# A change to a kernel

A Trainium2 kernel in raw Bass. Each change is traced through the code before it is run; then its result is given, and at the end why.

## The inputs

The reference program's inputs, by name, type and shape:

~~~text
x: float32 [8, 128, 512]
ctx_4096: float32 [8, 128, 512]
fside_Bx32xSxS2_0: float32 [8, 32, 128, 128]
mask_BxSxS2_bk0: bool [8, 128, 128]
L0_attn_up_w: float32 [128, 512]
L0_attn_gate_w: float32 [128, 512]
L0_attn_local_point: float32 [128]
L0_attn_local_approx_output: float32 [512, 128]
L0_attn_fuse_weight: float32 [512, 128, 6]
L0_attn_discount_factor: float32 [6]
L0_attn_ffn_gate_w: float32 [1248, 512]
L0_attn_ffn_up_w: float32 [1248, 512]
L0_attn_ffn_down_w: float32 [512, 1248]
L0_xattn_Wq: float32 [512, 4096]
L0_xattn_Wk: float32 [512, 4096]
L0_xattn_Wv: float32 [512, 4096]
L0_xattn_Wo: float32 [4096, 512]
L0_ffn_W_org: float32 [512, 512]
L0_ffn_lora_down: float32 [8, 512, 64]
L0_ffn_lora_up: float32 [8, 64, 512]
L0_ffn_lora_keys: float32 [8, 128]
L0_ffn_Wq: float32 [128, 512]
L1_attn_qkv_w: float32 [12288, 512]
L1_attn_out_w: float32 [512, 4096]
L1_attn_gate_w: float32 [4096, 512]
L1_attn_norm_w: float32 [4096]
L1_xattn_Wq: float32 [512, 512]
L1_xattn_Wk: float32 [512, 128]
L1_xattn_Wv: float32 [512, 128]
L1_xattn_Wo: float32 [512, 512]
L1_ffn_weight_q3: int8 [8192, 12]
L1_ffn_weight_norm: float32 [8192, 1]
L1_ffn_bias: float32 [512]
~~~

## The kernel

This version passes the check below. Parts that the changes do not touch are left out, as marked.

~~~python
import numpy as np
import concourse.bass as bass
from concourse import mybir
from contextlib import ExitStack
FP32 = mybir.dt.float32
F32R = mybir.dt.float32r
I32 = mybir.dt.int32
U8 = mybir.dt.uint8
ACT = mybir.ActivationFunctionType
ALU = mybir.AluOpType
AX = mybir.AxisListType
P = 128
B, S, D = 8, 128, 512
T = B * S
KC = D // P
# ... lines 16 to 21 left out
HG = 16
E, R = 8, 64
# ... lines 24 to 36 left out
L1A_EVENTS = ["C11q", "C21q", "R4", "C22q", "R5", "C12q", "C11k", "R6", "C21k", "R7",
              "C22k", "C12k", "R0", "R1", "R2", "R3"]
L1A_FIRST = ["R0", "R1", "R2", "R3", "C11q", "C21q", "C22q", "C12q", "C11k", "C21k", "C22k", "C12k"]
L1A_FILLS = ["P1q", "P2q", "P6q", "P7q", "P4q", "P5q", "R4", "P3q", "P1k", "R5", "P2k", "P6k", "R6", "P7k", "P4k",
             "R7", "P5k", "P3k", "P1g", "P2g", "P6g", "R0", "P7g", "R1", "P4g", "R2", "P5g", "R3", "P3g"]
L1A_FILLS_FIRST = ["R0", "R1", "R2", "R3", "P1q", "P2q", "P6q", "P7q", "P4q", "P5q", "P3q", "P1k", "P2k", "P6k",
                   "P7k", "P4k", "P5k", "P3k", "P1g", "P2g", "P6g", "P7g", "P4g", "P5g", "P3g"]
L1A_FILLS_LAST = ["R4", "R5", "R6", "R7"]
def halves(engine, groups, half, tail=True):
# ... lines 46 to 70 left out
SLOT = dict(
    taylor=[0] * 5,
    ffn=[1, 1, 1],
    l0x={3: 1, 4: 1, 0: 1 + FG, 1: 1 + FG},
    l0f={2: 1 + FG, 3: 1 + HG, 4: 1 + HG, 0: 1 + FG + HG, 1: 1 + FG + HG},
    l0f_up=2 + FG,
    l1a={3: 2 + HG, 4: 2 + HG, 0: 2 + FG + HG, 1: 2 + FG + HG, 2: 3 + FG},
# ... lines 78 to 81 left out
def build(nc, a):
    ctx = ExitStack()
    with ctx:
        def sb(name, shape, dt=FP32):
            return ctx.enter_context(nc.sbuf_tensor(name, shape, dt))
        def psum(name):
            return ctx.enter_context(nc.psum_tensor(name, [P, 512], FP32))
        def sem(name):
            return ctx.enter_context(nc.semaphore(name))
# ... lines 91 to 95 left out
        with ExitStack() as shared:
            QB = shared.enter_context(nc.sbuf_tensor("keys_second", [P, 2, 512], FP32))
            SH = shared.enter_context(nc.sbuf_tensor("sums_hi", [P, 768], F32R))
            SL = shared.enter_context(nc.sbuf_tensor("sums_lo", [P, 768], F32R))
# ... lines 100 to 109 left out
        with ExitStack() as shared:
            shared.enter_context(nc.sbuf_tensor("tokens_below", [P, 4, 2, 512], F32R))
            TL = shared.enter_context(nc.sbuf_tensor("tokens_lo", [P, 4, 2, 512], F32R))
        CH = sb("ctx_hi", [P, KC, T], F32R)
        with ExitStack() as shared:
            CR = shared.enter_context(nc.sbuf_tensor("ctx_again", [P, KC, T], FP32))
        CL = sb("ctx_lo", [P, KC, T], F32R)
        NA = 4096
        with ExitStack() as shared:
            QK = shared.enter_context(nc.sbuf_tensor("queries_keys", [P, 4, 512], FP32))
            VT = shared.enter_context(nc.sbuf_tensor("values", [P, HB, 256], FP32))
# ... lines 121 to 189 left out
        tp = psum("tp")
# ... lines 191 to 201 left out
        ln_stat, ln_aggr, ln_var, ln_std, ln_rstd, ln_x = (sem(n) for n in
            ("ln_stat", "ln_aggr", "ln_var", "ln_std", "ln_rstd", "ln_x"))
# ... lines 204 to 216 left out
        la_ssq = sem("la_ssq")
        y_zero, la_sg, la_gt, la_sqa, la_gfhi, la_gflo = (
            sem(n) for n in ("y_zero", "la_sg", "la_gt", "la_sqa", "la_gfhi", "la_gflo"))
        la_fm, la_gs, la_gw, la_v5 = (sem(n) for n in ("la_fm", "la_gs", "la_gw", "la_v5"))
        fb_full, fb_done = ([sem(f"{n}{b}") for b in range(3)] for n in ("fb_full", "fb_done"))
        la_bf, la_t, la_thi, la_tlo = sem("la_bf"), sem("la_t"), sem("la_thi"), sem("la_tlo")
        wa_s3, wa_hi, wa_ready, ws_add = ({s: sem(f"{n}{s}") for s in (3, 4, 1)} for n in
                                          ("wa_s3", "wa_hi", "wa_ready", "ws_add"))
        x_saved, x_back, c2_in, c2_hi, c2_ready = (sem(n) for n in ("x_saved", "x_back", "c2_in", "c2_hi", "c2_ready"))
# ... lines 226 to 231 left out
        def f32(ap):
            return ap.bitcast(FP32)
# ... lines 234 to 247 left out
        def event(i, name):
            if i is None:
                return L1A_FIRST.index(name)
            if isinstance(i, int) and i == HG - 1:
                return 12 + 16 * (HG - 1) + int(name[1]) - 4
            return i * 16 + (12 + L1A_EVENTS.index(name))
# ... lines 254 to 264 left out
        def filled_after(i, name):
# ... lines 266 to 268 left out
            if n >= 3:
                return event(i, order[n - 3]) if order[n - 3][0] == "R" else None
# ... lines 271 to 282 left out
        def parity(i, name):
            return event(0 if i is not None and not isinstance(i, int) else i, name) % 2
# ... lines 285 to 321 left out
        def _(sp):
            def load(s, k, src):
                if not isinstance(k, int) or k > 0:
                    sp.wait_ge(w_ready[s], k)
                sp.dma_start(RAW[:, s, :], src).then_inc(w_in[s], 16)
            def load_ctx(c):
                if c >= 2:
                    sp.wait_ge(c_ready, c - 1)
                sp.dma_start(FSF[:, (c % 2) * T:(c % 2 + 1) * T], a["ctx_t"][c]).then_inc(c_in[c % 2], 16)
            def load_x(n):
                sp.dma_start(X[:, n * HB:(n + 1) * HB, :],
                             a["x"][n * HB:(n + 1) * HB].rearrange("b p d -> p b d")).then_inc(x_in[n], 16)
            sp.dma_start(IDN[:], a["identity"]).then_inc(identity_in, 16)
# ... lines 335 to 337 left out
            for dst, name in zip(CONSTS, CONSTS_IN):
                sp.dma_start(dst, a[name]).then_inc(consts_in, 16)
            for s in range(1, NSLOT):
                load(s, 0, a["taylor_w"][s])
            sp.dma_start(MI[:], a["mask"]).then_inc(mask_in, 16)
# ... lines 343 to 348 left out
            def load_sides(i):
                for hf in range(2):
                    sp.wait_ge(sx_nm, i * B + (hf + 1) * HB)
                    src = a["side"][i, hf] if isinstance(i, int) else a["side"][bass.ds(i, 1), hf].rearrange("a p n -> (a p) n")
                    sp.dma_start(FS[:, hf].rearrange("p b h s -> p (b h s)"), src).then_inc(fs_in[hf], 16)
            sp.wait_ge(ta_lo, 2 * TAYLOR)
# ... lines 355 to 358 left out
            with sp.Fori(1, FG) as i:
# ... lines 360 to 363 left out
            sp.wait_ge(c_ready, KC)
            load(2, SLOT["l0f"][2], a["l0f_w"][0])
            with sp.Fori(0, HG - 1) as i:
# ... lines 367 to 381 left out
            def load_decay(i):
                sp.wait_ge(sc_done, i * B + 2 + SC["l1a"])
                src = a["decay"][i] if isinstance(i, int) else a["decay"][bass.ds(i, 1)].rearrange("a p n -> (a p) n")
                sp.dma_start(DT[:], src).then_inc(dt_in, 16)
            def rows_of(t, at):
                return t[at].rearrange("b p d -> p b d")
            for n in (0, 1, 3):
                load_l1a(0, n)
            for hf in range(2):
                at = slice(hf * HB, (hf + 1) * HB)
                sp.wait_ge(x_done, OU["l0f"] + (hf + 1) * HB)
                sp.dma_start(rows_of(a["out"], at), X[:, at, :]).then_inc(x_saved, 16)
            load_l1a(0, 2)
            load_l1a(0, 4)
            load_decay(0)
            for n in range(5):
                load_l1a(1, n)
            with sp.Fori(0, HG - 2) as i:
                load_l1a(i + 2, 0)
                load_decay(i + 1)
                for n in range(1, 5):
                    load_l1a(i + 2, n)
            load(3, SLOT["l1x"][3], a["l1x_w"][0])
            load_decay(HG - 1)
# ... lines 406 to 412 stand in the diff
            sp.wait_ge(x_saved, 32)
            sp.dma_start(X[:, 0:6, :], rows_of(a["out"], slice(0, 6))).then_inc(x_back, 16)
            load(2, SLOT["l1x"][2], a["l1x_w"][4])
            sp.wait_ge(la_gt, HG * B)
            sp.dma_start(X[:, 6:8, :], rows_of(a["out"], slice(6, 8))).then_inc(x_back, 16)
            load(3, SLOT["l1x_o"], a["l1x_w"][NSLOT])
            for b in range(B):
                sp.wait_ge(x_done, OU["l1f"] + b + 1)
                sp.dma_start(a["out"][b], X[:, b, :]).then_inc(out_done, 16)
            sp.wait_ge(out_done, 16 * B)
        @block.gpsimd
        def _(pool):
            def hold(*waits):
                for s, v in waits:
                    pool.wait_ge(s, v)
                pool.sem_inc(passed, 1)
            def split_lo(s, k):
                pool.wait_ge(w_hi[s], k + 1)
                pool.tensor_tensor(WL[:, s, :], RAW[:, s, :], f32(WH[:, s, :]), ALU.subtract).then_inc(w_ready[s], 1)
            def split(s, k, free=None):
                pool.wait_ge(w_in[s], k * 16 + 16)
                hold(*([free] if free else []))
                pool.tensor_tensor(WH[:, s, :], RAW[:, s, :], ONE[:].broadcast_to((P, PIECE)), ALU.mult).then_inc(w_hi[s], 1)
                pool.wait_ge(w_hi[s], k + 1)
                pool.tensor_tensor(WL[:, s, :], RAW[:, s, :], f32(WH[:, s, :]), ALU.subtract).then_inc(w_ready[s], 1)
            def split_ctx():
                for c in range(KC):
                    src = FSF[:, (c % 2) * T:(c % 2 + 1) * T]
                    pool.wait_ge(c_in[c % 2], 16 * (c // 2 + 1))
                    pool.tensor_tensor(CH[:, c, :], src, ONE[:].broadcast_to((P, T)), ALU.mult).then_inc(c_hi, 1)
                    pool.wait_ge(c_hi, c + 1)
                    pool.tensor_tensor(CL[:, c, :], src, f32(CH[:, c, :]), ALU.subtract).then_inc(c_ready, 1)
            pool.wait_ge(consts_in, 16 * len(CONSTS))
            pool.wait_ge(ln_x, B)
            for s in range(1, NSLOT):
                split(s, 0)
            split(0, SLOT["ffn"][0], (pj_full, PJ["taylor"] + 4))
            for s in range(1, 3):
                split(s, SLOT["ffn"][s], (ta_used, TAYLOR - 1 + 2 * s))
            split(3, SLOT["l0x"][3], (ta_used, 2 * (TAYLOR - 1)))
            split(4, SLOT["l0x"][4], (ou_full, OU["taylor"] + B))
            with pool.Fori(1, FG) as i:
                split(0, i + SLOT["ffn"][0], (pj_full, i * 8 + (PJ["ffn"] - 1)))
                split(1, i + SLOT["ffn"][1], (pj_full, i * 8 + PJ["ffn"]))
                split(2, i + SLOT["ffn"][2], (ou_full, i * B + OU["ffn"]))
# ... lines 458 to 464 left out
            pool.wait_ge(ln_x, 2 * B)
            split(0, SLOT["l0x"][0], (pj_full, PJ["l0x"]))
            pool.wait_ge(m_ready, 1)
            add_masks(0)
            split(1, SLOT["l0x"][1])
            split(2, SLOT["l0f"][2], (ou_full, OU["l0x"]))
# ... lines 471 to 480 left out
            pool.wait_ge(ln_x, 3 * B)
# ... lines 482 to 488 left out
            def third_sum(s, p):
                pool.wait_ge(w_in[s], (p + SLOT["l1a"][s]) * 16 + 16)
                pool.tensor_tensor(place(WW, s, 3), place(RAW, s, 0), place(RAW, s, 3), ALU.subtract).then_inc(wa_s3[s], 1)
            def whole_lo(s, p):
                pool.wait_ge(wa_hi[s], p * 2 + 2)
                pool.tensor_tensor(WL[:, s, 0:768], RAW[:, s, 0:768], f32(WH[:, s, 0:768]), ALU.subtract).then_inc(ws_add[s], 1)
                pool.tensor_tensor(place(WL, s, 3), place(WW, s, 3), f32(place(WH, s, 3)), ALU.subtract).then_inc(wa_ready[s], 1)
            def other_sums(s, p):
                pool.wait_ge(ws_add[s], p * 4 + 1)
                pool.tensor_tensor(place(RAW, s, 2), place(RAW, s, 3), place(RAW, s, 2), ALU.add).then_inc(ws_add[s], 1)
                pool.wait_ge(ws_add[s], p * 4 + 2)
                pool.tensor_tensor(place(RAW, s, 0), place(RAW, s, 2), place(RAW, s, 0), ALU.subtract).then_inc(ws_add[s], 1)
                pool.wait_ge(ws_add[s], p * 4 + 3)
                pool.tensor_tensor(place(RAW, s, 1), place(RAW, s, 1), place(RAW, s, 0), ALU.subtract).then_inc(ws_add[s], 1)
            def sums_lo(s, p):
                pool.wait_ge(w_hi[s], p + (SLOT["l1a"][s] + 1))
                pool.tensor_tensor(SL[:], RAW[:, s, 0:768], f32(SH[:]), ALU.subtract).then_inc(w_ready[s], 1)
            def next_weights(s, p, before):
                pool.wait_ge(la_v5, before * 3 + (QKG[s] + 1))
                third_sum(s, p)
                whole_lo(s, p)
                other_sums(s, p)
            def first_weights(s):
                third_sum(s, 0)
                whole_hi(s, 0)
                whole_lo(s, 0)
                other_sums(s, 0)
            pool.wait_ge(pj_full, PJ["l0f"] + B)
            first_weights(3)
            pool.wait_ge(pj_full, PJ["l0f"] + 2 * B)
# ... lines 519 to 530 stand in the diff
            with pool.Fori(0, HG - 2) as i:
                sums_lo(3, i + 1)
                next_weights(1, i + 1, i)
                sums_lo(4, i + 1)
                split_lo(0, i + (SLOT["l1a"][0] + 1))
                sums_lo(1, i + 1)
                next_weights(3, i + 2, i + 1)
                next_weights(4, i + 2, i + 1)
                split_lo(2, i + (SLOT["l1a"][2] + 1))
            sums_lo(3, HG - 1)
            next_weights(1, HG - 1, HG - 2)
            sums_lo(4, HG - 1)
            split_lo(0, SLOT["l1a"][0] + HG - 1)
            sums_lo(1, HG - 1)
            split_lo(2, SLOT["l1a"][2] + HG - 1)
            def ctx_lo_again(c):
                pool.wait_ge(c2_hi, c + 1)
                pool.tensor_tensor(CL[:, c, :], CR[:, c, :], f32(CH[:, c, :]), ALU.subtract).then_inc(c2_ready, 1)
            def both_heads(hf):
                at = slice(hf * HB, (hf + 1) * HB)
                pool.wait_ge(la_sqa, (HG - 1) * B + (hf + 1) * HB + 2)
                pool.tensor_tensor(SQ[:, at, 0:S], SQ[:, at, 0:S], SQ[:, at, S:2 * S], ALU.add).then_inc(la_ssq, 1)
            for c in range(2):
# ... lines 554 to 601 left out
        def _(pe):
# ... lines 603 to 615 left out
            def turn(l, batches):
                for b in batches:
                    n = PJ[f"ln{l}"] + b
                    pe.wait_ge(ln_x, B * l + b + 1)
# ... lines 620 to 623 left out
            def turn_rows(l, batches):
                for b in batches:
                    pe.wait_ge(ln_x, B * l + b + 1)
# ... lines 627 to 639 left out
            XT, C, W, A = (XTH, XTL), (CH, CL), (WH, WL), (AH, AL)
# ... lines 641 to 653 left out
            for hf in range(2):
                for b in range(hf * HB, (hf + 1) * HB):
                    n, bank = fill0(LN0_FILL[b])
                    pe.wait_ge(ln_x, b + 1)
# ... lines 658 to 868 left out
            def bank_of(i, name):
# ... lines 870 to 873 left out
                if e is not None:
                    pe.wait_ge(la_fm, e + 1)
# ... lines 876 to 881 left out
            def value_row(i, n):
                out = bank_of(i, f"R{n}")[:, 0:256]
                for c in range(KC):
                    last = mm3(out, rows(XT, n)(c), wcols(0, 0, 256, 256)(c), c == 0, c == KC - 1)
                last.then_inc(full(i, f"R{n}")[0], 1)
            def scores_l1a(i, hf, free):
                pe.wait_ge(*free)
                pe.wait_ge(sc_done, i * B + (SC["l1a"] + hf * HB + 2))
                for j in range(HB):
                    at = slice(j * S, (j + 1) * S)
                    for h in range(2):
                        last = pe.matmul(score(j)[:, h * S:(h + 1) * S], head_half(1, h, hf)[:, at], head_half(0, h, hf)[:, at],
                                         start=True, stop=True)
                    last.then_inc(sc_full, 1)
            def weighted(i, hf, n, ev):
                t = i * B + (hf * HB + n)
                pe.wait_ge(la_fm, ev + 1)
                pe.wait_ge(sc_done, t + (SC["l1a"] + 3))
                pe.wait_ge(pv_done, t + (PV["l1a"] + 1))
                v = part(PR, 4 + n) if hf else VT[:, n, :]
                for h in range(2):
                    last = pe.matmul(pv[:, h * S:(h + 1) * S], v[:, h * S:(h + 1) * S],
                                     part(PR, n)[:, h * S:(h + 1) * S], start=True, stop=True)
                last.then_inc(pv_full, 1)
# ... lines 906 to 916 left out
            def l1a_even(p, i):
                old = i is not None
                V = lambda n: weighted(i, 1, n, event(i, f"R{4 + n}")) if old else None
                O = lambda n: output_l1a(i, 1, n) if old else None
                R = lambda n: value_row(i, n) if old else None
# ... lines 922 to 927 left out
                seventh(i, "P6g", 1, p)
                O(1)
                V(2)
                scores_l1a(p, 0, (la_fm, event(i, "C21k") + 1))
                if old:
                    ready(0, p + SLOT["l1a"][0])
                R(0)
                O(2)
                V(3)
                seventh(i, "P7g", 1, p)
                R(1)
                O(3)
                seventh(i, "P4g", 1, p)
                R(2)
                seventh(i, "P5g", 1, p)
                R(3)
                seventh(i, "P3g", 1, p)
            def l1a_odd(i, p):
                values = i * 16 + 11
                new = p is not None
                V = lambda n: weighted(i, 0, n, i * 16 + (8 + n))
                O = lambda n: output_l1a(i, 0, n)
# ... lines 950 to 955 stand in the diff
                O(0)
                V(1)
                scores_l1a(i, 1, (la_fm, values + 1))
                q("P6")
                O(1)
                V(2)
                q("P7")
                q("P4")
                O(2)
                V(3)
                q("P5")
                R(4)
                O(3)
                q("P3")
                k("P1")
                R(5)
                k("P2")
                k("P6")
                R(6)
                k("P7")
                k("P4")
                R(7)
# ... lines 978 to 981 left out
            value_row(None, 0)
            turn_rows(3, (4, 5))
            value_row(None, 1)
            value_row(None, 2)
            turn_rows(3, (6, 7))
            value_row(None, 3)
# ... lines 988 to 990 left out
            for n, name in enumerate(("P6q", "P7q", "P4q", "P5q")):
                pe.wait_ge(la_tlo, n + 1)
                seventh(None, name, 3, 0)
            seventh(None, "P3q", 3, 0)
            for name in ("P1k", "P2k", "P6k", "P7k", "P4k", "P5k"):
                seventh(None, name, 4, 0)
            l1a_even(0, None)
            with pe.Fori(0, HG - 1) as i:
                l1a_odd(i, i + 1)
                l1a_even(i + 1, i)
            l1a_odd(HG - 1, None)
            def values_turned(hf):
                project(nth(PJ["l1xv"], 0, 0, hf), wcols(0, 0), wide(C, hf))
            def keys(hf, m):
                bank = key_banks[hf][m]
                for c in range(KC):
                    last = mm3(bank[:], wcols(3, m)(c), wide(C, hf)(c), c == 0, c == KC - 1)
                if m == 1:
                    last.then_inc(kr_full, 1)
            def sums(hf):
                pe.wait_ge(la_ssq, hf + 1)
                if hf:
                    pe.wait_ge(la_v, 1)
                for b in range(hf * HB, (hf + 1) * HB):
                    last = pe.matmul(tp[:, b:b + 1], SQ[:, b, 0:S], ONE[:], start=True, stop=True)
# ... lines 1016 to 1025 stand in the diff
            pe.wait_ge(fb_done[1], fill(HG - 1, "R5")[2])
            pe.wait_ge(la_fm, event(HG - 1, "R7") + 1)
            values_turned(0)
            tail("O", 0)
            tail("V", 1)
            values_turned(1)
            tail("O", 1)
            tail("V", 2)
            ready(3, SLOT["l1x"][3])
            pe.wait_ge(sc_done, 2 + SC["l1x"])
            keys(0, 0)
            tail("O", 2)
            tail("V", 3)
            keys(0, 1)
            tail("O", 3)
            sums(1)
            for f in range(2):
                n, bank = nth(PJ["l1xv"], 0, 0, 2 + f)
                pj_free(n)
                for b in range(HB):
                    last = pe.transpose(pj[bank][:, b * S:(b + 1) * S], TY[2 + f][:, b * S:(b + 1) * S], IDN[:])
                last.then_inc(pj_full, 1)
            pe.wait_ge(pv_done, PV["l1a"] + HG * B + 1)
# ... lines 1049 to 1098 left out
            def values(n):
# ... lines 1100 to 1155 left out
            for n in range(NG):
# ... lines 1157 to 1160 left out
                if n:
                    values(n - 1)
# ... lines 1163 to 1181 left out
            values(NG - 1)
# ... lines 1183 to 1191 left out
        def _(act):
            def hi(fill, dst, src, scale=1.0):
                act.wait_ge(pj_full, fill[0] + 1)
                act.activation(dst, src, ACT.Copy, scale=scale).then_inc(pj_hi, 1)
# ... lines 1196 to 1205 left out
            def rows_hi(l, batches):
                for b in batches:
                    act.wait_ge(lt_full, LT[l] + b + 1)
                    act.activation(XTH[:, :, b * S:(b + 1) * S], sc[b % 2][:].rearrange("p (c s) -> p c s", c=KC),
                                   ACT.Copy).then_inc(lt_hi, 1)
# ... lines 1211 to 1214 left out
            def weight_hi(s, k):
                act.wait_ge(w_in[s], k * 16 + 16)
                act.wait_ge(w_hi[s], k)
                act.activation(WH[:, s, :], RAW[:, s, :], ACT.Copy).then_inc(w_hi[s], 1)
# ... lines 1219 to 1224 left out
            act.activation(WH[:, 0, :], RAW[:, 0, :], ACT.Copy).then_inc(w_hi[0], 1)
# ... lines 1226 to 1230 left out
            for hf in range(2):
                for m in range(TAYLOR):
# ... lines 1233 to 1235 left out
                    act.activation(grp(AH, m), TY[3 * (m % 2)], ACT.Copy,
                                   scale=CE[:, m - 1:m] if m else 1.0).then_inc(ta_hi, 1)
            def ffn_half(now, before):
                for kind, f in FFN_STEPS:
                    if kind == "F" and now:
# ... lines 1241 to 1247 left out
                        else:
# ... lines 1249 to 1251 left out
                            act.activation(grp(AH, 2 * hf + j), HF[j], ACT.Copy).then_inc(ff_hi, 1)
            halves(act, FG, ffn_half, tail=False)
            half_deviation(1, 0)
            rows_hi(1, range(HB))
            half_deviation(1, 1)
            act.wait_ge(pj_done, PJ["l0x"])
            def l0x_half(now, before):
                for kind, n in L0X_STEPS:
                    l0x_step(now, before, kind, n)
                    if not before and kind == "F" and n in (1, 2):
                        rows_hi(1, (2 * n + 2, 2 * n + 3))
            def l0x_step(now, before, kind, n):
                if now if kind in "FS" else before:
# ... lines 1265 to 1275 left out
                    if kind == "F":
# ... lines 1277 to 1279 left out
                        if n < 4:
                            act.activation(QK[:, n, :], bank[:], ACT.Copy, scale=S ** -0.5 if n < 2 else 1.0).then_inc(pj_done, 1)
                        else:
                            act.activation(VT[:, n - 4, :], bank[:, 0:256], ACT.Copy).then_inc(pj_done, 1)
# ... lines 1284 to 1295 left out
                    elif kind == "T":
                        act.wait_ge(tp_full, t + 1)
                        act.activation(TA[:, n % 2, :], turned_probs(n), ACT.Copy).then_inc(tp_done, 1)
                    else:
                        act.wait_ge(pv_full, t + 1)
                        act.wait_ge(ou_full, t + OU["l0x"])
                        act.activation(tile_b(AH), pv[:, 0:256], ACT.Copy).then_inc(ct_hi, 1)
# ... lines 1303 to 1309 left out
            rows_hi(2, (0, 1))
# ... lines 1311 to 1314 left out
            rows_hi(2, (2,))
            l0x_tail("V", 3)
            rows_hi(2, (3,))
            l0x_tail("O", 3)
            half_deviation(2, 1)
            rows_hi(2, range(HB, B))
# ... lines 1321 to 1325 left out
            for hf in range(2):
                for e in range(KC):
                    n, bank = nth(PJ["l0f"], 0, 0, B + hf * 4 + e)
                    act.wait_ge(pj_done, n + 1)
                    act.activation(grp(AH, 4 * hf + e), TY[bank], ACT.Copy).then_inc(lf_hi, 1)
            half_deviation(3, 0)
            rows_hi(3, range(HB))
            half_deviation(3, 1)
            def opened(s, p):
                act.wait_ge(wa_s3[s], p + 1)
                act.activation(WH[:, s, 0:768], RAW[:, s, 0:768], ACT.Copy).then_inc(wa_hi[s], 1)
                act.activation(place(WH, s, 3), place(WW, s, 3), ACT.Copy).then_inc(wa_hi[s], 1)
            def sums_hi(s, p, before=None):
# ... lines 1339 to 1341 left out
                act.activation(SH[:], RAW[:, s, 0:768], ACT.Copy).then_inc(w_hi[s], 1)
            def first_out(i, name, u):
# ... lines 1344 to 1347 left out
                act.activation(P7[:], value_bank[b][:], ACT.Copy).then_inc(fb_done[b], 1)
            def sigmoid(i, name, src, wait):
                e = event(i, name)
                if not isinstance(e, int) or e >= 2:
                    act.wait_ge(la_fm, e - 1)
# ... lines 1353 to 1357 left out
            def row_value(i, n):
                sigmoid(i, f"R{n}", value_bank[fill(i, f"R{n}")[0]][:, 0:256], full(i, f"R{n}"))
            def gate(i, p, n):
                g = target("g", n)
                act.wait_ge(*taken(i, SUM_OF[n] + "g"))
                act.activation(g, g, ACT.Sigmoid).then_inc(la_gs, 1)
                k = ["11", "21", "22", "12"].index(n)
                act.wait_ge(la_gs, p * 4 + (k + 1))
                act.wait_ge(dt_in, p * 16 + 16)
                act.activation(g, g, ACT.Copy, scale=DT[:, 256 + PLACE_OF[n][0]:257 + PLACE_OF[n][0]]).then_inc(la_gw, 1)
            def gated(i, hf, n):
# ... lines 1369 to 1372 left out
                act.activation(tile_b(AH), GT[bank], ACT.Copy).then_inc(la_gfhi, 1)
                act.wait_ge(la_sqa, t + 1)
                act.activation(SQT[bank], pv[:, 0:256], ACT.Square).then_inc(pv_done, 1)
            def l1a_even(p, i):
                old = i is not None
                V = lambda n: gated(i, 1, n) if old else None
                R = lambda n: row_value(i, n) if old else None
                more = not (isinstance(p, int) and p == HG - 1)
                V(0)
                summed(i, "C22k")
                first_out(i, "P1g", p * 3 + 2)
                sums_hi(1, p, full(i, "P3k"))
                summed(i, "C12k")
                V(1)
                if more:
                    opened(3, p + 1)
                gate(i, p, "11")
                V(2)
                R(0)
                V(3)
                R(1)
                if more:
                    opened(4, p + 1)
                gate(i, p, "21")
                R(2)
                if old:
                    act.wait_ge(ou_full, i * B + (OU["l1a"] + B))
                    weight_hi(2, p + SLOT["l1a"][2])
                gate(i, p, "22")
                R(3)
                gate(i, p, "12")
# ... lines 1404 to 1420 stand in the diff
                sums_hi(3, p)
                summed(i, "C11q")
                V(1)
                V(2)
                opened(1, p)
                summed(i, "C21q")
                V(3)
                row_value(i, 4)
                summed(i, "C22q")
                sums_hi(4, p, full(i, "P3q"))
                first_out(i, "P1k", p * 3 + 1)
                row_value(i, 5)
                summed(i, "C12q")
                summed(i, "C11k")
                row_value(i, 6)
                summed(i, "C21k")
                row_value(i, 7)
                weight_hi(0, p + SLOT["l1a"][0])
            row_value(None, 0)
# ... lines 1440 to 1450 stand in the diff
                if m == 1:
                    first_out(None, "P1q", 0)
            summed(None, "C11q")
            summed(None, "C21q")
            summed(None, "C22q")
            sums_hi(4, 0, full(None, "P3q"))
            first_out(None, "P1k", 1)
            summed(None, "C12q")
            summed(None, "C11k")
            summed(None, "C21k")
            act.wait_ge(pv_done, PV["l1a"] + 1)
            l1a_even(0, None)
            with act.Fori(0, HG - 2) as i:
                l1a_odd(i, i + 1)
                l1a_even(i + 1, i)
            l1a_odd(HG - 2, HG - 1)
            l1a_even(HG - 1, HG - 2)
            l1a_odd(HG - 1, None)
            weight_hi(0, SLOT["l1x"][0])
            weight_hi(3, SLOT["l1x"][3])
            weight_hi(1, SLOT["l1x"][1])
            weight_hi(4, SLOT["l1x"][4])
# ... lines 1473 to 1476 left out
            def values_out(f):
# ... lines 1478 to 1480 left out
                act.activation(TY[2 + f], pj[bank][:], ACT.Copy).then_inc(pj_done, 1)
            def keys_out(hf, m):
                act.activation(KW[:, m, hf * HALF:(hf + 1) * HALF], key_banks[hf][m][:], ACT.Copy).then_inc(kr_out, 1)
# ... lines 1484 to 1497 left out
            for f in range(2):
                n, bank = nth(PJ["l1xv"], 0, 0, 2 + f)
                act.wait_ge(pj_full, n + 1)
                act.activation(AF[:, V1 + f * HALF:V1 + (f + 1) * HALF], pj[bank][:], ACT.Copy).then_inc(pj_done, 1)
# ... lines 1502 to 1505 left out
            def queries(hf, c):
# ... lines 1507 to 1509 left out
                act.activation(QUERIES[hf][:, c * HALF:(c + 1) * HALF], bank[:], ACT.Copy, scale=HD ** -0.5).then_inc(q_out, 1)
# ... lines 1511 to 1519 left out
            def turned_out(n, g):
# ... lines 1521 to 1524 left out
                act.activation(TW[:, t % NTW, :], turn_banks[t % 2][:], ACT.Copy).then_inc(tn_out, 1)
            def heads(b):
                act.wait_ge(pg_full, 2 * b + 2)
                act.wait_ge(ou_full, OU["l1x"] + b)
                act.activation(AH[:, ON1:ON1 + 512], pv[:], ACT.Copy).then_inc(lx_on, 1)
# ... lines 1530 to 1572 left out
        def _(dve):
            def lo(fill, hi_at, dst, src, hi_part, scale=None):
                dve.wait_ge(pj_hi, hi_at + 1)
                if scale is None:
                    dve.tensor_tensor(dst, src, f32(hi_part), ALU.subtract).then_inc(pj_done, 1)
                else:
                    dve.scalar_tensor_tensor(dst, src, scale, f32(hi_part), ALU.mult, ALU.subtract).then_inc(pj_done, 1)
# ... lines 1580 to 1603 left out
            def normed(l, between=None):
# ... lines 1605 to 1611 left out
                for b in range(B):
                    if b >= 2:
                        dve.wait_ge(pj_full, PJ[f"ln{l}"] + b - 1)
                    dve.tensor_scalar(PR[:, b % 2, :], X[:, b, :], MV[:, b, 0:1], RS[:, b:b + 1],
                                      ALU.subtract, ALU.mult).then_inc(ln_x, 1)
# ... lines 1617 to 1635 left out
            def row(l, b):
                if b >= 2:
                    dve.wait_ge(lt_full, LT[l] + b - 1)
                dve.tensor_scalar(PR[:, 2 + b % 2, :], X[:, b, :], MV[:, b, 0:1], RS[:, b:b + 1],
                                  ALU.subtract, ALU.mult).then_inc(ln_x, 1)
            def row_lo(l, b):
# ... lines 1642 to 1644 left out
                last = dve.tensor_tensor(XTL[at], turned, f32(XTH[at]), ALU.subtract)
# ... lines 1646 to 1652 left out
            def widen():
                dve.tensor_copy(QI[:], Q3[:].bitcast(U8).rearrange("p o (n k) -> p o n k", k=3)).then_inc(dq, 1)
                norm = QN[:].rearrange("p o g -> p (o g)")
                dve.tensor_tensor(QN2[:], norm, norm, ALU.add)
            def unpack(v):
                n, field = FIELD_END[v], FIELDS[v]
                byte = [QI[:, :, :, k] for k in range(3)]
                k, shift, mask = field[0]
                dve.wait_ge(dq, n)
                dve.tensor_scalar(QT[:], byte[k], shift, mask, SHR, AND).then_inc(dq, 1)
                if len(field) > 1:
                    k, mask, shift = field[1]
                    dve.tensor_scalar(QU[:], byte[k], mask, shift, AND, SHL).then_inc(dq, 1)
                    dve.wait_ge(dq, n + 2)
                    dve.tensor_tensor(QT[:], QT[:], QU[:], OR).then_inc(dq, 1)
                dve.wait_ge(dq, FIELD_END[v + 1] - 1)
                dve.tensor_copy(W8[:, :].rearrange("p (n v) -> p n v", v=8)[:, :, v],
                                QT[:].rearrange("p o n -> p (o n)")).then_inc(dq, 1)
            def dequantise(part):
# ... lines 1672 to 1682 left out
                dve.tensor_tensor(wg, wg, norm[:, g].unsqueeze(2).broadcast_to((P, 16, 32)), ALU.subtract).then_inc(w_deq, 1)
# ... lines 1684 to 1693 left out
            def row0(b):
                dve.tensor_scalar(PR[:, b % 4, :], X[:, b, :], MV[:, b, 0:1], RS[:, b:b + 1],
                                  ALU.subtract, ALU.mult).then_inc(ln_x, 1)
# ... lines 1697 to 1708 left out
            dve.tensor_tensor(WL[:, 0, :], RAW[:, 0, :], f32(WH[:, 0, :]), ALU.subtract).then_inc(w_ready[0], 1)
# ... lines 1710 to 1719 left out
            for hf in range(2):
# ... lines 1721 to 1731 left out
                dve.tensor_scalar(delta, pj[1 - bank0][:], LP[:], None, ALU.subtract).then_inc(ta_d, 1)
# ... lines 1733 to 1742 left out
                for m in range(TAYLOR):
# ... lines 1744 to 1755 left out
                    if m:
                        dve.scalar_tensor_tensor(grp(AL, m), TY[3 * (m % 2)], CE[:, m - 1:m], f32(grp(AH, m)),
                                                 ALU.mult, ALU.subtract).then_inc(ta_lo, 1)
                    else:
                        dve.tensor_tensor(grp(AL, m), TY[0], f32(grp(AH, m)), ALU.subtract).then_inc(ta_lo, 1)
                if hf:
                    taylor_outputs(1)
            def ffn_half(now, before):
                def chunk_lo(i, hf, j):
                    dve.wait_ge(ff_hi, i * 4 + (2 * hf + j + 1))
                    g = 2 * hf + j
                    dve.tensor_tensor(grp(AL, g), HF[j], f32(grp(AH, g)), ALU.subtract).then_inc(ff_lo, 1)
# ... lines 1768 to 1795 left out
            row(1, 0)
            row(1, 1)
            ffn_output(FG - 1, 1, 1)
            row_lo(1, 0)
            row(1, 2)
            row_lo(1, 1)
            row(1, 3)
# ... lines 1803 to 1808 left out
            row(1, 4)
            row(1, 5)
# ... lines 1811 to 1814 left out
            row(1, 6)
            row_lo(1, 5)
            row(1, 7)
# ... lines 1818 to 1822 left out
            def l0x_step(now, before, kind, n):
# ... lines 1824 to 1846 left out
                if now if kind in "FS" else before:
# ... lines 1848 to 1862 left out
                    elif kind == "V":
                        dve.wait_ge(ct_hi, t + 1)
                        dve.tensor_tensor(tile_b(AL), pv[:, 0:256], f32(tile_b(AH)), ALU.subtract).then_inc(pv_done, 1)
# ... lines 1866 to 1879 left out
            row(2, 0)
            row(2, 1)
# ... lines 1882 to 1884 left out
            row(2, 2)
# ... lines 1886 to 1888 left out
            row(2, 3)
# ... lines 1890 to 1903 left out
            row(2, 4)
            row(2, 5)
            row_lo(2, 4)
            row(2, 6)
            row_lo(2, 5)
            row(2, 7)
# ... lines 1910 to 1930 left out
            for hf in range(2):
                for e in range(KC):
# ... lines 1933 to 1939 left out
                    dve.tensor_tensor(grp(AL, 4 * hf + e), TY[bank], f32(grp(AH, 4 * hf + e)), ALU.subtract).then_inc(lf_lo, 1)
# ... lines 1941 to 1951 left out
            row(3, 0)
            row(3, 1)
# ... lines 1954 to 1956 left out
            row(3, 2)
            row_lo(3, 1)
            row(3, 3)
# ... lines 1960 to 1967 left out
            row(3, 4)
            row(3, 5)
# ... lines 1970 to 2005 left out
            def multiplied(i, name, dst, src):
                dve.wait_ge(la_sg, event(i, name) + 1)
                dve.tensor_tensor(dst, F[:, parity(i, name), 0:dst.shape[1]], src, ALU.mult).then_inc(la_fm, 1)
# ... lines 2009 to 2011 left out
            def value_row(i, n):
                dst = VT[:, n, :] if n < 4 else part(PR, n)
                multiplied(i, f"R{n}", dst, value_bank[fill(i, f"R{n}")[0]][:, 0:256])
            def gated(i, hf, n):
                t, bank, b = i * B + (hf * HB + n), n % 2, hf * HB + n
                if n == 0:
                    dve.wait_ge(la_gw, i * 4 + (2 * hf + 2))
# ... lines 2019 to 2023 left out
                dve.tensor_tensor(tile_b(AL), GT[bank], f32(tile_b(AH)), ALU.subtract).then_inc(la_gflo, 1)
# ... lines 2025 to 2029 left out
            def l1a_even(p, i):
# ... lines 2031 to 2034 left out
                R = lambda n: value_row(i, n) if old else None
# ... lines 2036 to 2042 left out
                    dve.wait_ge(la_gt, i * B + HB)
                c11(i, "g")
                sixth(i, "g")
                O(1)
                V(2)
                decayed(p, 0, 0)
                decayed(p, 0, 1)
                R(0)
                O(2)
                V(3)
                if old:
                    dve.wait_ge(la_gt, i * B + B)
                with_seventh(i, "g")
                decayed(p, 0, 2)
                decayed(p, 0, 3)
                R(1)
                O(3)
                c21(i, "g")
                R(2)
                c22(i, "g")
                R(3)
                c12(i, "g", u + 2)
            def l1a_odd(i, p):
# ... lines 2066 to 2094 stand in the diff
                dve.wait_ge(sc_full, i * B + (SC["l1a"] + HB))
                c11(i, "q")
                O(0)
                V(1)
                sixth(i, "q")
                queries_keys(i, "C11q")
                O(1)
                V(2)
                decayed(i, 1, 0)
                decayed(i, 1, 1)
                dve.wait_ge(sc_full, i * B + (SC["l1a"] + B))
                with_seventh(i, "q")
                c21(i, "q")
                O(2)
                V(3)
                queries_keys(i, "C21q")
                dve.wait_ge(la_gw, i * 4 + 4)
                decayed(i, 1, 2)
                decayed(i, 1, 3)
                c22(i, "q")
                value_row(i, 4)
                O(3)
                queries_keys(i, "C22q")
                c12(i, "q", u)
                value_row(i, 5)
                queries_keys(i, "C12q")
                c11(i, "k")
                sixth(i, "k")
                queries_keys(i, "C11k")
                value_row(i, 6)
                with_seventh(i, "k")
                c21(i, "k")
                queries_keys(i, "C21k")
                value_row(i, 7)
                c22(i, "k")
            def token_sums(b):
                k = b - HB
                turned = sc[b % 2][:].rearrange("p (c s) -> p c s", c=KC)
                at = slice(k * S, (k + 1) * S)
                sums = [TW4[:, j][:, :, at] for j in range(4)]
                dve.wait_ge(la_bf, k + 1)
                dve.wait_ge(lt_hi, LT[3] + b + 1)
                dve.tensor_tensor(sums[0], turned[:, 0:2], BF[:, 0:2, at], ALU.subtract).then_inc(la_t, 1)
                dve.wait_ge(la_t, 4 * k + 1)
                dve.tensor_tensor(sums[1], turned[:, 2:4], sums[0], ALU.subtract).then_inc(la_t, 1)
                dve.wait_ge(la_t, 4 * k + 2)
                dve.tensor_tensor(sums[2], sums[1], BF[:, 0:2, at], ALU.subtract).then_inc(la_t, 1)
                dve.tensor_tensor(sums[3], BF[:, 2:4, at], sums[1], ALU.subtract).then_inc(la_t, 1)
            def tokens_lo(m, j):
                dve.wait_ge(la_thi, m + 1)
# ... lines 2145 to 2156 stand in the diff
            row_lo(3, 6)
            value_row(None, 2)
            token_sums(7)
            row_lo(3, 7)
            value_row(None, 3)
            for m, j in enumerate((1, 2, 3, 0)):
                tokens_lo(m, j)
            dve.wait_ge(la_t, 4 * HB)
            c11(None, "q")
            sixth(None, "q")
            queries_keys(None, "C11q")
            with_seventh(None, "q")
            c21(None, "q")
            queries_keys(None, "C21q")
            c22(None, "q")
            queries_keys(None, "C22q")
            c12(None, "q", 0)
            c11(None, "k")
            queries_keys(None, "C12q")
            sixth(None, "k")
            queries_keys(None, "C11k")
            with_seventh(None, "k")
            c21(None, "k")
            queries_keys(None, "C21k")
            c22(None, "k")
            dve.wait_ge(y_zero, 2)
            l1a_even(0, None)
            with dve.Fori(0, HG - 1) as i:
# ... lines 2185 to 2192 stand in the diff
                dve.tensor_scalar(SS[:, at], tp[:, at], 1.0 / (2 * HG * P), EPS, ALU.mult, ALU.add).then_inc(la_v, 1)
            def scaled(hf):
                at = slice(hf * HB, (hf + 1) * HB)
                dve.wait_ge(la_a, hf + 1)
                dve.reciprocal(YR[:, at], SSD[:, at]).then_inc(la_v, 1)
            def add_scaled(b):
                dve.wait_ge(la_v, 2 * (b // HB) + 2)
                dve.wait_ge(x_back, 32 if b >= 6 else 16)
                dve.scalar_tensor_tensor(X[:, b, :], Y[:, b, :], YR[:, b:b + 1], X[:, b, :],
                                         ALU.mult, ALU.add).then_inc(la_y, 1)
            def stats(b):
                dve.wait_ge(la_y, b + 1)
# ... lines 2205 to 2210 stand in the diff
                if n >= 2:
                    for b in (2 * n - 4, 2 * n - 3):
                        add_scaled(b)
                if n < HB - 1:
                    output_l1a(HG - 1, 1, n)
            def turn_row(l, b):
                if b >= 2:
                    dve.wait_ge(pj_full, PJ[f"ln{l}"] + b - 1)
                dve.tensor_scalar(PR[:, b % 2, :], X[:, b, :], MV[:, b, 0:1], RS[:, b:b + 1],
                                  ALU.subtract, ALU.mult).then_inc(ln_x, 1)
            def turn_lo(l, b):
                n, bank = nth(PJ[f"ln{l}"], 0, 0, b)
                at = (slice(None), slice(None), slice(b * S, (b + 1) * S))
                lo((n, bank), HI[f"ln{l}"] + b, XTL[at], pj[bank][:].rearrange("p (c s) -> p c s", c=KC), XTH[at])
            for b in range(HB):
                stats(b)
            half_deviation(4, 0)
            output_l1a(HG - 1, 1, HB - 1)
            mean_square(1)
            half_rstd(4, 0)
            turn_row(4, 0)
            turn_row(4, 1)
# ... lines 2233 to 2267 left out
            def heads(b):
                dve.wait_ge(lx_on, b + 1)
                at = slice(ON1, ON1 + 512)
                dve.tensor_tensor(AL[:, at], pv[:], f32(AH[:, at]), ALU.subtract).then_inc(on_done, 1)
# ... lines 2272 to 2282 left out
            dve.tensor_tensor(WL[:, 3, :], RAW[:, 3, :], f32(WH[:, 3, :]), ALU.subtract).then_inc(w_ready[3], 1)
# ... lines 2284 to 2305 left out
            def add_bias(b):
                dve.wait_ge(ln_x, 5 * B + b + 1)
# ... lines 2308 to 2356 left out
def kernel(**inputs):
# ... lines 2358 to 2379 left out
    l0f = np.concatenate([square(g[F0 + "W_org"].T),
                          square(g[F0 + "lora_down"].transpose(1, 0, 2).reshape(D, E * R)),
                          square(g[F0 + "lora_up"].reshape(E * R, D))])
# ... lines 2383 to 2386 left out
    l1a = np.stack([in_blocks(qkv[0]), in_blocks(qkv[1]), in_blocks(g[L1 + "gate_w"]), in_cols(qkv[2]),
                    out_rows(g[L1 + "out_w"].T)], 1)
# ... lines 2389 to 2403 left out
    experts = (np.arange(E * R)[None, :] // R == np.arange(E)[:, None]).astype(np.float32)
# ... lines 2405 to 2426 left out
~~~

## The check

Each version is built for the chip and then run in the instruction-level simulator with its race detector on. The run must end, and the outputs must be finite and agree with the reference within bounds. A version can fail by a data race, a semaphore race, a deadlock, NaN or inf, wrong values, a read of memory that it has not written, or a refusal by the build. The simulator fills memory that was never written with NaN and refuses most reads of bytes that still belong to an earlier tile.

## Change 1, to the kernel above

~~~diff
--- before.py
+++ after.py
@@ -406,7 +406,7 @@
             load(4, SLOT["l1x"][4], a["l1x_w"][1])
             load(0, SLOT["l1x"][0], a["l1x_w"][2])
             load(1, SLOT["l1x"][1], a["l1x_w"][3])
-            sp.wait_ge(la_gs, 4 * HG)
+            sp.wait_ge(la_gs, 4 * HG - 1)
             for c in range(KC):
                 sp.dma_start(CR[:, c, :], a["ctx_t"][c]).then_inc(c2_in, 16)
             sp.wait_ge(sc_full, SC["l1a"] + HG * B)
@@ -519,12 +519,12 @@
             split(0, SLOT["l1a"][0])
             first_weights(4)
             pool.wait_ge(ou_full, OU["l0f"] + B)
+            sums_lo(3, 0)
+            pool.wait_ge(la_tlo, 2)
             first_weights(1)
-            pool.wait_ge(ln_x, 4 * B)
+            sums_lo(4, 0)
+            split(2, SLOT["l1a"][2])
             pool.memset(SQ[:], 0.0).then_inc(y_zero, 1)
-            sums_lo(3, 0)
-            split(2, SLOT["l1a"][2])
-            sums_lo(4, 0)
             sums_lo(1, 0)
             next_weights(3, 1, 0)
             next_weights(4, 1, 0)
@@ -950,6 +950,21 @@
                 R = lambda n: value_row(i, n)
                 q = lambda name: seventh(i, name + "q", 3, p) if new else None
                 k = lambda name: seventh(i, name + "k", 4, p) if new else None
+                if not new:
+                    V(0)
+                    R(4)
+                    O(0)
+                    V(1)
+                    scores_l1a(i, 1, (la_fm, values + 1))
+                    O(1)
+                    V(2)
+                    R(5)
+                    O(2)
+                    V(3)
+                    R(6)
+                    O(3)
+                    R(7)
+                    return
                 V(0)
                 q("P1")
                 q("P2")
@@ -1016,10 +1031,11 @@
                 last.then_inc(la_ss, 1)
             def tail(kind, n):
                 if kind == "V":
-                    weighted(HG - 1, 1, n, event(HG - 1, "R7"))
+                    weighted(HG - 1, 1, n, event(HG - 1, f"R{4 + n}"))
                 else:
                     output_l1a(HG - 1, 1, n)
             tail("V", 0)
+            pe.wait_ge(la_fm, event(HG - 1, "R6") + 1)
             sums(0)
             ready(0, SLOT["l1x"][0])
             pe.wait_ge(c2_ready, KC)
@@ -1404,17 +1420,21 @@
             def l1a_odd(i, p):
                 V = lambda n: gated(i, 0, n)
                 if p is None:
+                    def whole_ctx(c):
+                        act.wait_ge(c2_in, 16 * KC)
+                        act.activation(CH[:, c, :], CR[:, c, :], ACT.Copy).then_inc(c2_hi, 1)
                     V(0)
+                    row_value(i, 4)
                     V(1)
                     V(2)
-                    row_value(i, 4)
+                    row_value(i, 5)
+                    whole_ctx(0)
                     V(3)
-                    row_value(i, 5)
-                    act.wait_ge(c2_in, 16 * KC)
-                    for c in range(KC):
-                        act.activation(CH[:, c, :], CR[:, c, :], ACT.Copy).then_inc(c2_hi, 1)
-                        if c in (1, 3):
-                            row_value(i, 6 + c // 2)
+                    row_value(i, 6)
+                    whole_ctx(1)
+                    row_value(i, 7)
+                    whole_ctx(2)
+                    whole_ctx(3)
                     return
                 V(0)
                 first_out(i, "P1q", p * 3)
@@ -1440,11 +1460,12 @@
             rows_hi(3, (4, 5))
             row_value(None, 1)
             row_value(None, 2)
-            rows_hi(3, (6, 7))
-            row_value(None, 3)
+            rows_hi(3, (6,))
             act.wait_ge(x_saved, 32)
             act.wait_ge(ln_x, 4 * B)
             sums_hi(3, 0)
+            rows_hi(3, (7,))
+            row_value(None, 3)
             act.wait_ge(la_t, 4 * HB)
             for m, j in enumerate((1, 2, 3, 0)):
                 act.activation(TH[:, j], TW4[:, j], ACT.Copy).then_inc(la_thi, 1)
@@ -2066,29 +2087,31 @@
                 V = lambda n: gated(i, 0, n)
                 O = lambda n: output_l1a(i, 0, n)
                 if p is None:
+                    def lower_ctx(c):
+                        dve.wait_ge(c2_hi, c + 1)
+                        dve.tensor_tensor(CL[:, c, :], CR[:, c, :], f32(CH[:, c, :]), ALU.subtract).then_inc(c2_ready, 1)
                     V(0)
+                    value_row(i, 4)
+                    widen()
                     O(0)
-                    widen()
                     V(1)
                     unpack(0)
                     O(1)
                     V(2)
                     decayed(i, 1, 0)
                     decayed(i, 1, 1)
-                    value_row(i, 4)
+                    value_row(i, 5)
+                    unpack(1)
                     O(2)
                     V(3)
+                    dve.wait_ge(la_gw, i * 4 + 4)
                     decayed(i, 1, 2)
                     decayed(i, 1, 3)
-                    value_row(i, 5)
-                    unpack(1)
+                    value_row(i, 6)
                     O(3)
-                    for n in range(6, 8):
-                        value_row(i, n)
-                        unpack(n - 4)
-                        c = n - 4
-                        dve.wait_ge(c2_hi, c + 1)
-                        dve.tensor_tensor(CL[:, c, :], CR[:, c, :], f32(CH[:, c, :]), ALU.subtract).then_inc(c2_ready, 1)
+                    value_row(i, 7)
+                    lower_ctx(2)
+                    lower_ctx(3)
                     return
                 u = p * 3
                 V(0)
@@ -2145,12 +2168,12 @@
                 dve.tensor_tensor(TL[:, j], TW4[:, j], f32(TH[:, j]), ALU.subtract).then_inc(la_tlo, 1)
             for b in range(2, HB):
                 first_whole(b)
+            row(3, 6)
             token_sums(4)
             row_lo(3, 4)
-            row(3, 6)
+            row(3, 7)
             token_sums(5)
             row_lo(3, 5)
-            row(3, 7)
             value_row(None, 0)
             value_row(None, 1)
             token_sums(6)
@@ -2185,8 +2208,6 @@
                 l1a_odd(i, i + 1)
                 l1a_even(i + 1, i)
             l1a_odd(HG - 1, None)
-            for v in range(4, 8):
-                unpack(v)
             def mean_square(hf):
                 at = slice(hf * HB, (hf + 1) * HB)
                 dve.wait_ge(la_ss, hf + 1)
@@ -2205,6 +2226,9 @@
                 dve.bn_stats(ST[:, b, :], X[:, b, :]).then_inc(ln_stat, 1)
             for n in range(HB):
                 gated(HG - 1, 1, n)
+                if n < 3:
+                    unpack(2 + 2 * n)
+                    unpack(3 + 2 * n)
                 if n == 1:
                     mean_square(0)
                     scaled(0)
~~~

### Trace

1. Hunks in order.
- SP: the wait before the `CR` loads drops from `4 * HG` to `4 * HG - 1` on `la_gs`.
- Pool prologue: `ln_x` wait removed; `sums_lo(3, 0)` and `sums_lo(4, 0)` earlier, `la_tlo` wait of 2 added before `first_weights(1)`, `split(2)` and the `SQ` memset later.
- PE `l1a_odd(HG-1, None)`: R4 to R7 spread among V and O. PE tail: V(n) waits for R(4+n) instead of R7, and `sums(0)` gains a wait for R6.
- ACT last odd half: rows and four `CH` copies interleaved. ACT prologue: `sums_hi(3, 0)` before `rows_hi(3, (7,))` and `row_value(None, 3)`.
- DVE last odd half: rows earlier, a `la_gw` wait, `lower_ctx(2)` and `lower_ctx(3)`, unpacks 2 and 3 removed. DVE prologue: `row(3, 6)`, `row(3, 7)` earlier. Unpacks 2 to 7 go into the `gated(HG - 1, 1, n)` loop.

2. Does 63 on `la_gs` free what the `CR` DMA overwrites? `TL` sits after a 4096-element placeholder opened in a closed stack; `CH` then takes the placeholder's 4096 elements, and `CR`, then `CL`, the 4096 after it. So `CR`, `CL` and `TL` are the same bytes. `TL` is read by the sevenths using token sums. The prologue names them: `("P6q", "P7q", "P4q", "P5q")` each wait on `la_tlo`, counts 1 to 4; P1, P2 and P3 have no such wait. The gate product using `TL` last is therefore P5g, with P3g after it in PE order.

3. Gates run in order "11", "21", "22", "12", so `la_gs` 63 is the sigmoid of C22g of head 15. ACT reaches it after `taken(i, ...)`, fed by DVE `c22`, which stands between `R(2)` and `R(3)`, matching PE's P5g between `R(2)` and `R(3)`; `c12` pairs with P3g. The bodies of `c22` and `seventh` are left out, but this pairing makes 63 imply P5g complete. The missing sigmoid covers only P3g, which needs no token sum. The increments come from ACT alone, in order.

4. Can the pool prologue stop? `sums_lo(3, 0)` needs `w_hi[3]` from ACT `sums_hi(3, 0)`, which waits `x_saved` 32 and `ln_x` 32. Neither needs slot 1. `la_tlo` 2 needs `TH` copies after `la_t` 16, which need row 7 turned and row value 3 issued: slot 0, already split earlier by `split(0, SLOT["l1a"][0])`. PE first reads slot 1 in `l1a_even(0, None)`, after all q and k sevenths. No cycle there.

5. `sums_lo(4, 0)` waits on ACT `sums_hi(4, 0, full(None, "P3q"))`, so `SL` is overwritten only after PE finished P3q with it. DVE stops at `dve.wait_ge(y_zero, 2)`, after all k sums; ACT's `sums_hi(4, 0)` needs only C11q, C21q and C22q of DVE, before that wait. The memset thus arrives. It also inherits `ln_x` 32: pool waited on `w_hi[3]`, raised by ACT after `act.wait_ge(ln_x, 4 * B)`. The removed wait is covered.

6. Rows 6 and 7. `row(3, 6)` waits for turn 4, `row(3, 7)` for turn 5. PE does `turn_rows(3, (4, 5))` after `value_row(None, 0)` and needs rows 4 and 5 only, both written earlier. DVE then does token sums 4 and 5 and, after each, `row_lo(3, 4)` and `row_lo(3, 5)`, which release the `sc` banks for turns 6 and 7. ACT now blocks at `ln_x` 32 after `rows_hi(3, (6,))`; DVE issues `row(3, 7)` before anything needing hi 6 or 7. ACT has row values 1 and 2 behind it, so DVE `value_row(None, 2)` proceeds. This closes.

7. Last odd half, head 15, by hand. `values` is 251; V(n) needs `la_fm` at 249 + n, and R0 to R3 bring it to 252.
- PE: V0, R4, O0, V1, scores, O1, V2, R5, O2, V3, R6, O3, R7.
- ACT: V0, r4, V1, V2, r5, ctx0, V3, r6, ctx1, r7, ctx2, ctx3.
- DVE: V0, r4, widen, O0, V1, unpack, O1, V2, two decays, r5, unpack, O2, V3, two decays, r6, O3, r7, lower 2, lower 3.

r4 on DVE needs PE R4, issued before O0. r5 needs PE R5, before O2. r6 needs R6, before O3. ACT's sigmoid wait `la_fm, e - 1` is 251 for R4 and 254 for R7, meaning R5 finished (252 + 2); both are met. R7 reuses R4's bank by `order[n - 3]`, and R4 is consumed long before.

8. Could ACT's `c2_in` wait before V3 close a loop? SP must first load slots 3, 4, 0, 1, whose `w_ready` comes from the pool's head-15 splits, raised during `l1a_odd(HG - 2, HG - 1)` and `l1a_even(HG - 1, HG - 2)`. None depends on V3 of head 15. All four DMAs must land for 64, the only value awaited, so partial increments do not matter; the Trainium skill's DMA page asks for the full count.

9. In-place `CL` over `CR`: pool takes c = 0 and 1, DVE 2 and 3, each after `c2_hi` at c + 1, raised by ACT's read of that chunk. `c2_ready` reaches 4 for PE. All elementwise operands remain in SBUF. The new `la_gw` wait of 64 is met by gates issued before ACT entered this half.

10. Tail V(n): `la_fm` at event R(4+n) covers its value part, and `sc_done` its probabilities. What else did waiting for R7 protect? `sums(0)` writes `tp`. If `tp` is a value bank, its last fill must be consumed. L1A_FILLS_LAST restarts at R4; `pe.wait_ge(fb_done[1], fill(HG - 1, "R5")[2])` suggests R5 in bank 1, so R6 in 2 and R7 in 0. The added R6 wait fits `tp` as bank 2. The definition of `value_bank` is left out. `values_turned(0)` still has its own R7 wait.

11. Unpacks: 0 and 1 in the odd half, then 2,3 / 4,5 / 6,7 for n = 0, 1, 2. All eight run in order, so `dq` counts follow FIELD_END. They now end before `gated(HG - 1, 1, 3)`, so the `la_gt` 128 wait ahead of the `X[:, 6:8]` reload still lies behind them. The addresses of `QI`, `QT` and `W8` are left out; nothing printed shows a new writer to them in that span. `widen` moved ahead of O0 but follows r4, which implies PE's R4 and all PE work before it.

12. No printed line gives a failure. The riskiest new access is the `CR` DMA over `TL` with `la_gs` at 63; the C22g sigmoid behind P5g closes it, since P3g reads no token sum. Second is `sums(0)` in `tp`, closed by the R6 wait if the bank order is as inferred. The forecast is a pass, with doubt left for unseen aliases of the unpack buffers.

Verdict before the run: it passes the check (chance of passing: 76 in 100).

### Result

The version passed the check. It also gave the right result on a Trainium2 chip.

## Why change 1 passed

A near version failed with a data race:

~~~text
PsumBankConflict: PSUM bank conflict (core 0): PE WRITE(tp) and the earlier DVE READ(tp) both use PSUM bank 4, partitions 0-31, and nothing orders them: the earlier instruction is DVE instruction #2861 and engine PE is only synchronized with DVE instructions through #2858.
Prior Instruction I-8471 : DVE TensorTensor wait:S[la_sg]>=255 out=[dt.float32@probs_set+1536:[[2048, 128], [1, 256]]] in=[dt.float32@side_set+1024:[[2048, 128], [1, 256]], dt.float32@tp_set:[[512, 128], [1, 256]]] op=AluOpType.mult  update:S[la_fm]++1
[cut]
~~~

From that version to this one:

~~~diff
--- before.py
+++ after.py
@@ -1036,4 +1036,5 @@
                     output_l1a(HG - 1, 1, n)
             tail("V", 0)
+            pe.wait_ge(la_fm, event(HG - 1, "R6") + 1)
             sums(0)
             ready(0, SLOT["l1x"][0])
~~~

The place most easily broken is `sums(0)`, which writes `tp` on PE. `tp` also serves as a value bank: the near version's message shows a DVE multiply with `tp_set` as input and wait `la_sg` >= 255. Since `multiplied` waits for `event(i, name) + 1`, and R6 of head 15 is event 12 + 240 + 6 - 4 = 254, that multiply is R6's.

In the kernel before the change, `tail("V", 0)` waited for R7, so `la_fm` had to reach 256 and R6 was covered. The change makes V(n) wait for R(4+n), so V(0) asks only for 253. Without another wait, PE can reach `sums(0)` while R6 is still being read, which is the reported conflict on bank 4. The only line that differs, `pe.wait_ge(la_fm, event(HG - 1, "R6") + 1)`, waits for 255, the increment attached to that very DVE read.

The message states that the pair is unordered. The Trainium skill's PSUM page supplies the rule: two engines must not access one bank and quadrant at once, and a semaphore must order them by bank. The near version on a chip: not run. This version passed in the simulator and on the chip.

The trace in hindsight. The forecast was right. Step 10 decided it: it asked what the R7 wait had also protected and named `sums(0)`, `tp` and the R6 wait. Its bank order was inferred, `value_bank` being left out; the message confirms that R6 is read from `tp`. One phrase is false: step 5 puts `dve.wait_ge(y_zero, 2)` after all k sums, but the prologue prints no `c12(None, "k")` before that wait, and ACT's `summed(i, "C12k")` stands in `l1a_even`. Its conclusion does not need that phrase, since `sums_hi(4, 0)` follows only the three q sums. Steps 2 and 3 rest on a guess about the left-out `seventh`: P3q also follows the `la_tlo` waits, so the prologue alone does not show that P3 reads no token sum. The passes are consistent with the reduced `la_gs` wait of 63, and with the unpack buffers having no conflicting alias, without showing why. The recounted values 249 + n, 252, 254 and 64 agree with the code.

To carry over. When a wait on an in-order counter is lowered so that work can start earlier, check every later instruction on that engine that relied on the old value, especially a PSUM write into a bank another engine was still reading.
